# A change to a kernel

A Trainium2 kernel in raw Bass. Each change is traced through the code before it is run; then its result is given, and at the end why.

## The inputs

From the reference program:

~~~python
kernel_name = 'mk_recurrent_d2_jaxref_r8_56ee85'
~~~

The reference program's inputs, by name, type and shape:

~~~text
L0_attn_x: float32 [4, 1024, 128]
L0_attn_Wq: float32 [128, 128]
L0_attn_Wk: float32 [128, 128]
L0_attn_Wv: float32 [128, 128]
L0_attn_Wproj: float32 [128, 128]
L0_attn_lq1: float32 [8]
L0_attn_lk1: float32 [8]
L0_attn_lq2: float32 [8]
L0_attn_lk2: float32 [8]
L0_ffn_w_gate: float32 [352, 128]
L0_ffn_w_up: float32 [352, 128]
L0_ffn_w_down: float32 [128, 352]
L1_attn_Wq: float32 [128, 128]
L1_attn_Wk: float32 [128, 128]
L1_attn_Wv: float32 [128, 128]
L1_attn_Wo: float32 [128, 128]
L1_attn_norm_const: float32 [1, 16, 1, 1]
L1_ffn_wg: float32 [8, 128]
L1_ffn_w1: float32 [8, 256, 128]
L1_ffn_w3: float32 [8, 256, 128]
L1_ffn_w2: float32 [8, 128, 256]
~~~

## The kernel

This version passes the check below. Parts that the changes do not touch are left out, as marked.

~~~python
import math
from contextlib import ExitStack, contextmanager
import numpy as np
import concourse.bass as bass
from concourse import mybir
F32 = mybir.dt.float32
F16 = mybir.dt.float16
U32 = mybir.dt.uint32
ALU = mybir.AluOpType
ACT = mybir.ActivationFunctionType
AX = mybir.AxisListType
ds = bass.ds
P = 128
BATCH, T, C = 4, 1024, 128
TILES = BATCH * T // P
GT = 4
GROUPS = TILES // GT
GN = GT * P
HEADS0 = 8
SUB = 2 * HEADS0
HD = 8
QUADS = 4
PAIRS = QUADS // 2
RB = P // QUADS
KB = T // P
QC = 512
NQC = T // QC
INNER = 352
BLK = 16
ICH = [(0, 128), (128, 128), (256, 96)]
HEADS1 = 16
EXPERTS, EI = 8, 256
TB = T // P
FIRST, EARLIER = BATCH - 1, BATCH - 2
# ... lines 35 to 41 stand in the diff
HELD = ((EARLIER * 2 * T - EXPERTS * (P - 1) + P - 1) // P) // BODY
WHOLE = ((FIRST * 2 * T - EXPERTS * (P - 1) + P - 1) // P) // TRIO
PARTS = 4
PARTS_OF = PARTS * EXPERTS
LISTS = (0, HELD * BODY, BODIES * BODY)
# ... lines 47 to 53 stand in the diff
LN_EPS = 1e-5
FP4_SLOPE = 2.0 ** 22 / 6.0
FP4_BASE = 2.0 ** 22 * 4.0 / 3.0
FP4_SHRINK = 1.0 - 2.0 ** -22
class Memory:
    pass
def bcast(ap, axis, n):
    wide = ap.unsqueeze(axis)
    shape = list(wide.shape)
    shape[axis] = n
    return wide.broadcast_to(shape)
def once(eng, sem, count):
    if not (isinstance(count, int) and count <= 0):
        eng.wait_ge(sem, count)
@contextmanager
def phase(nc, label, carried=()):
    sems = list(carried)
    with ExitStack() as ctx:
        def sb(name, cols, dt=F32):
            return ctx.enter_context(nc.sbuf_tensor(f"{label}_{name}", [P, cols], dt))[:, :]
        def bank(name, banks=1, dt=F32):
            return ctx.enter_context(nc.psum_tensor(f"{label}_{name}", [P, banks * (512 if dt == F32 else 1024)], dt))[:, :]
        def sem(name):
            sems.append(nc.alloc_semaphore(name=f"{label}_{name}"))
            return sems[-1]
        yield sb, bank, sem
        nc.clear_and_free_semaphores(sems)
        nc.all_engine_barrier()
def load_x(eng, io, m, b, start=0, end=KB):
    src = io["L0_attn_x"].rearrange("b (t p) c -> b p t c", p=P)[b]
    dst = m.x[:, b * T:(b + 1) * T].rearrange("p (t c) -> p t c", c=C)
    return eng.dma_start(dst[:, start:end], src[:, start:end])
def project_phase(nc, io, m):
    with phase(nc, "project") as (sb, bank, sem), ExitStack() as ctx:
        HQK = 2 * SUB
        stats, moments = sb("stats", GT * 6), sb("moments", GT * 2)
        sdev, rstd, pad, warm = sb("sdev", GT), sb("rstd", GT), sb("pad", 1), sb("root_loaded", 1)
        xn = [sb(f"xn{i}", GN) for i in range(2)]
        xn_t = [sb(f"xn_t{i}", GN) for i in range(2)]
        sq = sb("qk_square", GT * HQK * HD)
        ssum, sroot, rrms = sb("qk_sum", GT * HQK), sb("qk_root", GT * HQK), sb("qk_rrms", GT * HQK)
        qcos, qsin = sb("qk_cos", GT * HQK * HD), sb("qk_sin", GT * HQK * HD)
        rot, unit = ([sb(f"{what}_{n}", GT * SUB * HD) for n in "qk"] for what in ("rotated", "unit"))
        parts = [[sb(f"parts_{n}{i}", GT * SUB * RB, F16) for n in "qk"] for i in range(2)]
        ps_xt = bank("ps_xt")
        ps_qkv = bank("ps_qkv", 4)
        ps_turn = [bank(f"ps_turn{i}", 1, F16) for i in range(2)]
        FP4 = 6 * P + INNER
        fp4_power, fp4_ratio = sb("fp4_power", FP4), sb("fp4_ratio", FP4)
        fp4_amax, fp4_scale, fp4_inverse = (sb(f"fp4_{n}", FP4 // BLK) for n in ("amax", "scale", "inverse"))
        ps_w = bank("ps_w")
        fp4_step = [sem(f"fp4_step{i}") for i in range(8)]
        w_turned, w_kept = sem("w_turned"), [sem(f"w_kept{j}") for j in range(3)]
        x_in, fp4_in = [sem(f"x_in{b}") for b in range(1, BATCH)], sem("fp4_in")
        x_first, att_in, rope_in, small_in = [sem(f"x_first{i}") for i in range(2)], sem("att_in"), sem("rope_in"), sem("small_in")
# ... lines 109 to 112 left out
        for gu in range(2):
            jobs.append([(fp4_ratio[0:r, (3 * gu + i) * P:(3 * gu + i + 1) * P], r, P) for i, (_, r) in enumerate(ICH)])
# ... lines 115 to 126 left out
        rotated, unit_made = ([sem(f"{what}_{n}") for n in "qk"] for what in ("rotated", "unit_made"))
# ... lines 128 to 131 left out
        qk_psum = qkv4[:, :, 0:2 * C].rearrange("p t (h d) -> p t h d", d=HD)
# ... lines 133 to 139 left out
        def run(eng, body, after=lambda u: None):
# ... lines 141 to 151 left out
        def qk_home(group, q):
            g, odd = group
            dst = m.qk[:, ds((g - odd) * (QUADS * T) + q * 2 * T, 2 * T)].rearrange("p (w n) -> p w n", w=2)
            return dst[:, :, odd * GN:(odd + 1) * GN], ps_turn[q % 2].rearrange("p (w n) -> p w n", w=2)
        LAST_GROUP = (GROUPS - 1, (GROUPS - 1) % 2)
        def first_products(group):
            return group is not None and isinstance(group[0], int) and group[0] == 0
        block = ctx.enter_context(nc.Block())
        @block.vector
        def _(dve):
# ... lines 162 to 185 left out
            def statistics(group):
                g, odd = group
                once(dve, normed, g)
                if isinstance(g, int) and g < 2:
                    dve.wait_ge(x_first[g], 16)
                if isinstance(g, int) and g == 2:
                    for seq in range(1, BATCH):
                        dve.wait_ge(x_in[seq - 1], 16)
                for j in range(GT):
                    ins = nc.vector.bn_stats(stats[:, 6 * j:6 * j + 6], m.x[:, ds(g * GN + j * P, P)])
# ... lines 196 to 201 left out
            def normalise(group):
# ... lines 203 to 208 left out
                for j in range(GT):
                    ins = nc.vector.tensor_scalar(xn[odd][:, j * P:(j + 1) * P], m.x[:, ds(g * GN + j * P, P)],
# ... lines 211 to 218 left out
            def turn_half(group, h):
                g, odd = group
                tiles = slice(h * GT // 2, (h + 1) * GT // 2)
                if h == 0 and isinstance(g, int) and g == 0:
# ... lines 223 to 265 left out
            def after(u):
# ... lines 267 to 276 left out
                if u == GROUPS:
# ... lines 278 to 282 left out
                    for i, (_, r) in enumerate(ICH):
# ... lines 284 to 293 left out
        def _(sp):
# ... lines 295 to 306 left out
            with sp.Fori(0, GROUPS // 2) as it:
                for half in range(2):
                    sp.wait_ge(normed, 2 * it + half + 1)
                    sp.dma_start(m.xn[:, ds((2 * it + half) * GN, GN)], xn[half]).then_inc(xn_saved[half], 16)
# ... lines 311 to 314 left out
        def _(pool):
# ... lines 316 to 335 left out
            nc.gpsimd.affine_select(out=m.ident, in_=m.ident, compare_op=ALU.not_equal, fill=1.0, base=0,
                                    pattern=[[-1, P]], channel_multiplier=1).then_inc(ident_made, 1)
            heads = m.block_mask.rearrange("p (h d) -> p h d", d=HD)
            nc.gpsimd.affine_select(out=heads, in_=heads, compare_op=ALU.is_ge, fill=0.0, base=0,
                                    pattern=[[-HD, HEADS1], [0, HD]], channel_multiplier=1).then_inc(const_made, 1)
            pool.wait_ge(const_made, 3)
            nc.gpsimd.affine_select(out=heads, in_=heads, compare_op=ALU.is_ge, fill=0.0, base=HD - 1,
                                    pattern=[[HD, HEADS1], [0, HD]], channel_multiplier=-1)
            run(pool, body)
        @block.scalar
        def _(act):
# ... lines 347 to 350 left out
            def square(group, h):
# ... lines 352 to 354 left out
                nc.scalar.activation(sq.rearrange("p (t c) -> p t c", t=GT)[:, tiles], qkv4[:, tiles, 0:2 * C],
                                     ACT.Square).then_inc(squared, 1)
                dst = m.v[:, ds((g - odd) * (T // 2), T)].rearrange("p (w t d) -> p t w d", w=PAIRS, d=C // PAIRS)
                nc.scalar.activation(dst[:, odd * GT + h * GT // 2:odd * GT + (h + 1) * GT // 2],
                                     qkv4[:, tiles, 2 * C:3 * C].rearrange("p t (w d) -> p t w d", d=C // PAIRS),
# ... lines 360 to 425 left out
        def _(pe):
            def stay_awake(n):
                for _ in range(n):
# ... lines 429 to 441 left out
            def body(a, b, c, d):
                if b:
                    g, odd = b
                    if isinstance(g, int) and g == 0:
                        pe.wait_ge(v_centred, 1)
                    pe.wait_ge(xt_kept, g + 1)
                    for h in range(2):
                        once(pe, half_turned[h], g)
                        once(pe, v_kept[h], g)
                        for j in range(h * GT // 2, (h + 1) * GT // 2):
                            ins = nc.tensor.matmul(qkv4[:, j, 0:3 * C], xn_t[odd][:, j * P:(j + 1) * P],
                                                   m.att_w[:, 0:3 * C], start=True, stop=True)
                        ins.then_inc(qkv_made[h], 1)
                if d:
                    g, odd = d
                    if isinstance(g, int) and g == 0:
# ... lines 458 to 480 left out
            def turn_weights(j):
                at = 0
                for src, rows, cols in jobs[j]:
                    ins = nc.tensor.transpose(ps_of[j][0:cols, at:at + rows], src, m.ident[0:rows, 0:rows])
                    at += rows
# ... lines 486 to 488 left out
            for _ in range(4):
# ... lines 490 to 536 left out
def attention_phase(nc, io, m):
    with phase(nc, "attend") as (sb, bank, sem), ExitStack() as ctx:
# ... lines 539 to 562 left out
        zeros = sb("zeros", ROW)
        ring = [bank(f"ring{i}", 2) for i in range(3)]
# ... lines 565 to 570 left out
        s_made, exp_made = ([[sem(f"{n}{k}_{p}") for p in range(2)] for k in range(NU)] for n in ("s_made", "exp_made"))
# ... lines 572 to 612 left out
        def _(sp):
# ... lines 614 to 617 left out
            def clear(a):
                sp.dma_start(blank[ds(a, 1)].rearrange("a p r c -> (a p) r c"), bcast(zeros, 1, BLANK)).then_inc(slots_blank, 16)
            sp.wait_ge(zero_made, 1)
            with sp.Fori(1, ITER - 1) as it:
                for slot in range(2):
                    sp.wait_ge(s_made[NU - 1][1], 2 * it + slot + 1)
                    sp.dma_start(qk_slot[slot], m.qk[:, ds((2 * it + slot + 2) * 2 * T, 2 * T)]).then_inc(qk_staged[slot], 16)
# ... lines 625 to 630 left out
        def _(pool):
            def stage_v(it, slot):
                src = m.v[:, ds(it * AO, AO)].rearrange("p (j h d) -> p j h d", h=QUADS, d=2 * HD)
# ... lines 634 to 639 left out
            def mask(it, k):
                slot, u = divmod(k, NU)
                for pair in range(2):
                    pool.wait_ge(exp_made[u][pair], 2 * it + slot + 1)
                    pool.sem_inc(mask_go, 1)
                    for _, _, at, _ in UNITS[u][1]:
                        edge = probs(k, pair)[:, :, at:at + P]
                        ins = nc.gpsimd.affine_select(out=edge, in_=edge, compare_op=ALU.is_ge, fill=0.0, base=0,
                                                      pattern=[[0, 2], [1, P]], channel_multiplier=-1)
                    ins.then_inc(masked[u], 1)
            def square_heads(it):
                once(pool, head_var_made, it)
                pool.wait_ge(o_joined[NQC - 1], it + 1)
                ao = m.ao[:, ds(it * AO, AO)]
# ... lines 654 to 686 left out
        def _(act):
# ... lines 688 to 703 left out
            def place(it, n):
# ... lines 705 to 710 left out
                if (i := at_tile(n, DOWN + 1, 0)) is not None:
                    act.wait_ge(down_made, 4 * it + i + 1)
                    nc.scalar.activation(ty, ps_f[:, 0:P], ACT.Tanh, scale=0.25).then_inc(ty_made, 1)
                    if isinstance(it, int) and it == ITER - 1 and i >= GT - 2:
# ... lines 715 to 717 left out
        def _(dve):
            def divide_o(it, slot, qc):
# ... lines 720 to 725 left out
                if slot == 1:
                    dve.wait_ge(o_divided[qc], 2 * it + 2)
                    both = m.ao[:, ds(it * AO + qc * NOB * 2 * HD, NOB * 2 * HD)].rearrange("p (c d) -> p c d", d=2 * HD)
                    nc.vector.tensor_tensor(both, dst, o_scaled[qc].rearrange("p (c d) -> p c d", d=2 * HD),
                                            ALU.add).then_inc(o_joined[qc], 1)
            def round_x(it, part):
                ins = fp4_part(nc, dve, part, m.xn[:, ds(it * GN, GN)], x_buf, xq, 1e-12, xq_step, it + 2)
# ... lines 733 to 748 left out
            def place(it, n):
# ... lines 750 to 755 left out
                if isinstance(it, int) and it == 0:
# ... lines 757 to 780 left out
                if (i := at_tile(n, DOWN + 1, 2)) is not None:
                    dve.wait_ge(ty_made, 4 * it + i + 1)
                    nc.vector.scalar_tensor_tensor(out=m.g0[:, ds(it * GN + i * P, P)], in0=ty, scalar=1.0, in1=ps_f[:, 0:P],
# ... lines 784 to 786 left out
                for part, (step, tick) in enumerate(((6, 3), (7, 0), (8, 0), (11, 3), (12, 0), (16, 3), (18, 0))):
                    if n == 4 * step + tick and not (isinstance(it, int) and it == ITER - 1):
# ... lines 789 to 791 left out
                if isinstance(it, int) and it == ITER - 1 and n == FIRST_REC:
                    dve.wait_ge(first_dev_made, 1)
                    nc.vector.reciprocal(first_rec, first_dev).then_inc(first_rec_made, 1)
                if n == LATE:
                    if isinstance(it, int) and it == ITER - 1:
# ... lines 797 to 799 left out
                    nc.vector.tensor_reduce(m.head_var[:, ds(it * NH, NH)], head_sq.rearrange("p (n d) -> p n d", d=2 * HD),
# ... lines 801 to 808 left out
        def _(pe):
            def wait_free(it, *use):
# ... lines 811 to 814 left out
                if user[0] == "x":
                    if not (isinstance(it, int) and it == 0):
# ... lines 817 to 833 left out
            def stay_awake(n):
                for _ in range(n):
                    nc.tensor.matmul(ps_o[:, 0:P], m.ident, m.ident, start=True, stop=True)
            def scores(it, k, pair):
                slot, u = divmod(k, NU)
                qc, segs = UNITS[u]
                first = isinstance(it, int) and it == 0
# ... lines 841 to 845 left out
                for j, off, at, cols in segs:
                    for s in range(2):
                        rows = slice(RB * (2 * pair + s), RB * (2 * pair + s + 1))
                        ins = nc.tensor.matmul(dst[:, s * QC + at:s * QC + at + cols], qk[rows, T + j * P:T + (j + 1) * P],
                                               qk[rows, qc * QC + off:(qc + 1) * QC], start=True, stop=True)
# ... lines 851 to 871 left out
            def gate(it, i):
                first = isinstance(it, int) and it == 0
# ... lines 874 to 880 left out
            def turn_hidden(it, i):
                if isinstance(it, int) and it == 0 and i == 0:
# ... lines 883 to 894 left out
            def place(it, n):
                k, tick = divmod(n, 4)
                first = isinstance(it, int) and it == 0
# ... lines 898 to 921 left out
            for _ in range(14):
# ... lines 923 to 927 left out
def load_tile(sp, m, s, t):
    return copy_tile(sp, m, s, sp.value_load(m.tile_place[0:1, ds(t, 1)], min_val=0, max_val=PLACES - 1))
def copy_tile(sp, m, s, place):
    src = m.slots.rearrange("(n p) c -> n p c", p=P)[ds(place, 1)].rearrange("a p c -> (a p) c")
    return sp.dma_start(m.x_pairs[s // TRIO][:, s % TRIO * ROW:(s % TRIO + 1) * ROW], src)
def scatter_rows(pool, m, rows, scattered):
    for t, c in rows:
        u, j = divmod(t, TB)
        pool.indirect_dma_start(m.slots, bass.IndirectOffsetOnAxis(m.slot_index[u][c][:, j:j + 1], 0),
                                m.rows[c][:, t * ROW:(t + 1) * ROW], None).then_inc(scattered, 16)
def linear_stage(nc, io, m, sb, bank, sem):
# ... lines 939 to 947 left out
    qk_sq = sb("qk_square", HT * 2 * C)
    qk = sb("qk1", TB * 2 * C)
# ... lines 950 to 954 left out
    order, logit, rest = (sb(n, LG) for n in ("expert_order", "logits", "logits_rest"))
# ... lines 956 to 958 left out
    before, earlier = sb("tokens_before", P), sb("parts_before", PARTS_OF * PARTS_OF)
    before16, ones16 = sb("tokens_before16", P, F16), sb("ones16", P, F16)
    tile_no, tile_nof = sb("tile_number_int", LIST, U32), sb("tile_number", LIST)
    own_no, own_nof = sb("own_number_int", 2, U32), sb("own_number", 2)
    tile_sel, tile_exp = sb("tile_select", 2 * PARTS_OF), sb("tile_expert", BODIES * BODY)
# ... lines 964 to 968 left out
    base = sb("part_base", PARTS_OF + 1)
    lead = [sb("lead", EXPERTS * EXPERTS), xt]
    tile_off = sb("tile_offset", LIST)
    digit, word, carry = sb("digit", BODIES * BODY), sb("body_word", BODIES), sb("carried_word", BODIES)
    after = sb("next_expert", BODIES, U32)
# ... lines 974 to 983 left out
    row_marked = sem("row_marked")
# ... lines 985 to 990 left out
    lists_made, counted, tile_offs = sem("lists_made"), sem("counted"), sem("tile_offs")
# ... lines 992 to 1003 left out
    qk_tile = qk.rearrange("p (t c) -> p t c", c=2 * C)
    batch = lambda x, u: x[:, u * T:(u + 1) * T]
    row = lambda c, t: m.rows[c][:, t * ROW:(t + 1) * ROW]
    token = lambda t: m.rows[0][:, t * ROW:t * ROW + C]
    lead_of = lambda c: m.rows[c].rearrange("p (t c) -> p t c", c=ROW)[:, :, C + 1]
# ... lines 1009 to 1013 left out
    def sync(sp):
# ... lines 1015 to 1017 left out
        rows = [m.rows[c].rearrange("p (t c) -> p t c", c=ROW) for c in range(2)]
        for u in range(BATCH):
# ... lines 1020 to 1023 left out
            sp.dma_start(rows[1][:, u * TB:(u + 1) * TB, 0:C],
                         rows[0][:, u * TB:(u + 1) * TB, 0:C]).then_inc(row_copied, 16)
    def vector(dve):
# ... lines 1027 to 1107 left out
        def norm_qk(u, part):
# ... lines 1109 to 1115 left out
            nc.vector.scalar_tensor_tensor(out=dst, in0=bcast(nrec.rearrange("p (t h) -> p t h", t=HT), 3, HD), scalar=1e12,
                                           in1=bank_pair(part)[:, :, 0:2 * C].rearrange("p t (h d) -> p t h d", d=HD),
# ... lines 1118 to 1151 left out
        def lead_parts(g):
# ... lines 1153 to 1155 left out
            next(nc.vector.tensor_tensor(base[:, 0:B].rearrange("p (s e) -> p s e", e=EXPERTS),
                                         until[:, 0:B].rearrange("p (s e) -> p s e", e=EXPERTS),
                                         bcast(first_base, 1, B // EXPERTS), ALU.add), g, 2)
            nc.vector.tensor_tensor(jump[:, 0:V], base[:, 1:V + 1], base[:, 0:V], ALU.subtract)
# ... lines 1160 to 1191 left out
        by_body = tile_exp.rearrange("p (b s) -> p b s", s=BODY)
# ... lines 1193 to 1195 left out
        def spell_words(g):
            lo, hi = LISTS[g] // BODY, LISTS[g + 1] // BODY
# ... lines 1198 to 1201 left out
            word_step(nc.vector.tensor_tensor(carry[:, lo:hi], by_body[:, lo:hi, BODY - 2], by_body[:, lo:hi, BODY - 1], ALU.add), g, 2)
            word_step(nc.vector.tensor_scalar(word[:, lo:hi], word[:, lo:hi], float(EXPERTS ** 2), None, ALU.mult), g, 3)
        def spell_bodies(g):
            lo, hi = LISTS[g] // BODY, LISTS[g + 1] // BODY
            one, last = max(lo, 1), max(lo - 1, 0)
            word_step(nc.vector.scalar_tensor_tensor(out=word[:, one:hi], in0=carry[:, one - 1:hi - 1],
                                                     scalar=float(EXPERTS) ** (2 - BODY), in1=word[:, one:hi],
# ... lines 1209 to 1211 left out
            word_step(nc.vector.tensor_scalar(after[:, last:hi - 1], after[:, last:hi - 1], 3 * (BODY + 2), None,
# ... lines 1213 to 1241 left out
        for i in range(BODY):
            nc.vector.memset(digit.rearrange("p (b s) -> p b s", s=BODY)[:, :, i], float(EXPERTS ** i))
# ... lines 1244 to 1248 left out
        nc.vector.memset(base[:, PARTS_OF:PARTS_OF + 1], float(EXPERTS * ROOM))
# ... lines 1250 to 1258 left out
        nc.vector.tensor_copy(own_nof, own_no)
        nc.vector.tensor_copy(tile_nof, tile_no).then_inc(const_made, 1)
        dve.wait_ge(const_made, 5)
        dve.wait_ge(ones_made, 1)
        def turn(u, heads=True, tokens=True, result=True):
            first_choice(u)
            if result:
                mask_kv(u - 1)
            second_logits(u)
            norm_sums(u, 0)
            second_choice(u)
            norm_qk(u, 0)
            if tokens:
                gate(u + 1)
            norm_sums(u, 1)
            if not tokens:
                count_first()
                lead_parts(0)
                end_parts(0)
                code_tiles(0)
            norm_qk(u, 1)
            norm_sums(u, 2)
            if tokens:
                stat(u + 1)
            if not tokens:
                place_tiles(0)
            norm_qk(u, 2)
            if tokens:
                norm_terms(u + 1)
            norm_sums(u, 3)
            if not tokens:
                spell_words(0)
            if u >= EARLIER:
                hold(u - EARLIER)
            place_pairs(u)
            if tokens:
                norm_end(u + 1)
            norm_qk(u, 3)
            if heads:
                turn_heads(u + 2)
        run(dve, turn)
        spell_bodies(0)
        mask_kv(FIRST)
        return list_rest
    def gpsimd(pool):
        def scatter(u, part):
            paced_by, count = [(index_made, u + 1), (qk_normed[3], u + 1), (kv_masked, u + 1), (nsum_made[0], u + 2),
                               (qk_normed[0], u + 2), (nsum_made[1], u + 2), (qk_normed[1], u + 2),
                               (nsum_made[2], u + 2)][part]
            pool.wait_ge(paced_by, count)
            pool.wait_ge(row_copied, 16 * (u + 1))
            pool.wait_ge(index_made, u + 1)
            pool.sem_inc(scatter_go, 1)
            pairs = [(u * TB + part, c) for c in range(2)]
            scatter_rows(pool, m, pairs, scattered[u])
# ... lines 1314 to 1319 stand in the diff
        nc.gpsimd.iota(own_no, pattern=[[SQUARE, 2]], base=0, channel_multiplier=1).then_inc(numbers_made, 1)
        pool.wait_ge(const_made, 2)
        nc.gpsimd.affine_select(out=before, in_=before, compare_op=ALU.is_ge, fill=0.0, base=-1,
                                pattern=[[1, P]], channel_multiplier=-1).then_inc(const_made, 1)
        parts = earlier.rearrange("p (a b) -> p a b", b=PARTS_OF)
        nc.gpsimd.affine_select(out=parts, in_=parts, compare_op=ALU.is_ge, fill=0.0, base=-1,
                                pattern=[[1, PARTS_OF], [-1, PARTS_OF]], channel_multiplier=0).then_inc(const_made, 1)
        def heads_ready(u):
            pool.wait_ge(hrstd_made, u)
            normalise_heads(nc.gpsimd, m, u, hrstd[:, u * NH:(u + 1) * NH], y[u - 1]).then_inc(head_normed, 1)
        def turn(u, heads=True, tokens=True, result=True):
            if u >= 1:
                for part in range(TB):
# ... lines 1333 to 1339 stand in the diff
    def scalar(act):
        def dev(u):
            act.wait_ge(mom_made, u + 1)
            nc.scalar.activation(sdev, moments.rearrange("p (t k) -> p t k", k=2)[:, :, 1], ACT.Sqrt,
                                 bias=m.eps_ln[:, 0:1]).then_inc(sdev_made, 1)
        def norm(u):
            act.wait_ge(shift_made, u + 1)
            for h in range(2 if u else 1):
                for j in half(h)[:TB if h == 0 else TB // 2 - SHARE]:
                    ins = nc.scalar.activation(token(u * TB + j), m.x[:, u * T + j * P:u * T + (j + 1) * P], ACT.Identity,
                                               bias=shift[:, j:j + 1], scale=rstd[:, j:j + 1])
                ins.then_inc(normed[h], 1)
        def keep_x(u, h):
            cols = slice(h * T // 2, (h + 1) * T // 2)
            act.wait_ge(x_turned[h], u + 1)
            nc.scalar.activation(xt[:, cols], ps_f[:, cols], ACT.Copy).then_inc(xt_kept[h], 1)
        def square_qk(u, part):
            act.wait_ge(qkv_made[part], u + 1)
            if part >= 1:
                act.wait_ge(nsum_made[part - 1], u + 1)
            else:
                once(act, nsum_made[QKV - 1], u)
            nc.scalar.activation(qk_sq.rearrange("p (t c) -> p t c", t=HT), bank_pair(part)[:, :, 0:2 * C],
                                 ACT.Square).then_inc(qk_squared[part], 1)
            nc.scalar.activation(v[:, part * HT * P:(part + 1) * HT * P].rearrange("p (t c) -> p t c", t=HT),
                                 bank_pair(part)[:, :, 2 * C:3 * C], ACT.Copy).then_inc(v_kept[part], 1)
        def root_qk(u, part):
            act.wait_ge(nsum_made[part], u + 1)
            nc.scalar.activation(nroot, nsum, ACT.Sqrt).then_inc(nroot_made[part], 1)
        def keep_kvo(u):
            act.wait_ge(kvo_made, u + 1)
            nc.scalar.activation(kvo, ps_b[:, P:2 * P], ACT.Copy).then_inc(kvo_kept, 1)
        def keep_q(u):
            act.wait_ge(q_turned, u + 1)
            nc.scalar.activation(q_t, ps_b, ACT.Copy).then_inc(qt_kept, 1)
        def keep_s(u):
            act.wait_ge(s_made, u + 1)
            nc.scalar.activation(batch(m.s1, u), ps_b, ACT.Copy).then_inc(s_kept, 1)
        nc.scalar.activation(hdev, m.head_var, ACT.Sqrt, bias=m.eps_head[:, 0:1],
                             scale=HEAD_SCALE).then_inc(hdev_made, 1)
        dev(0), norm(0), keep_x(0, 0), keep_x(0, 1), square_qk(0, 0), root_qk(0, 0)
        def turn(u, heads=True, tokens=True, result=True):
            square_qk(u, 1)
            root_qk(u, 1)
            if result:
                keep_s(u - 1)
            square_qk(u, 2)
            root_qk(u, 2)
            if tokens:
                dev(u + 1)
            square_qk(u, 3)
            if tokens:
                norm(u + 1)
            root_qk(u, 3)
            if tokens:
# ... lines 1395 to 1410 left out
    def tensor(pe):
        def stay_awake(n):
            for _ in range(n):
# ... lines 1414 to 1443 left out
        def project_qkv(u, part):
# ... lines 1445 to 1448 left out
            for j in range(HT):
                tile = part * HT + j
                ins = nc.tensor.matmul(bank_pair(part)[:, j, 0:3 * C], xt[:, tile * P:(tile + 1) * P], m.att_w[:, 4 * P:7 * P],
# ... lines 1452 to 1465 left out
        def multiply_kv(u, part):
# ... lines 1467 to 1473 left out
            for j in range(part * HT, (part + 1) * HT):
                ins = nc.tensor.matmul(ps_b[:, 0:P], v[:, j * P:(j + 1) * P], qk_tile[:, j, C:2 * C],
# ... lines 1476 to 1478 left out
        def turn_q(u):
            pe.wait_ge(kvo_kept, u + 1)
            pe.wait_ge(route, routed(u, 13))
            for j in range(TB):
                ins = nc.tensor.transpose(ps_b[:, j * P:(j + 1) * P], qk_tile[:, j, 0:C], m.ident)
# ... lines 1484 to 1486 left out
            nc.tensor.matmul(ps_b[:, P:2 * P], kv, m.att_w[:, 7 * P:8 * P], start=True, stop=True).then_inc(kvo_made, 1)
        def attend(u):
            pe.wait_ge(qt_kept, u + 1)
            for j in range(TB):
                ins = nc.tensor.matmul(ps_b[:, j * P:(j + 1) * P], q_t[:, j * P:(j + 1) * P], kvo, start=True, stop=True)
            ins.then_inc(s_made, 1)
        project(0)
        for _ in range(24):
            nc.tensor.matmul(ps_b[:, 512:512 + P], m.ident, m.ident, start=True, stop=True)
        turn_x(0)
        route_logits(0), project_qkv(0, 0)
        def turn(u, heads=True, tokens=True, result=True):
            if tokens:
                project(u + 1)
            project_qkv(u, 1)
            if result:
                attend(u - 1)
            project_qkv(u, 2)
            count_ranks(u)
            project_qkv(u, 3)
            for part in range(QKV - 1):
                multiply_kv(u, part)
            if tokens:
                turn_x(u + 1)
                route_logits(u + 1)
            multiply_kv(u, QKV - 1)
            if tokens:
                project_qkv(u + 1, 0)
                stay_awake(2)
                multiply_kvo(u)
                stay_awake(3)
                turn_q(u)
        def last(what):
            if what == "multiplied":
                multiply_kvo(FIRST)
            if what == "turned":
                turn_q(FIRST)
            if what == "attended":
                attend(FIRST)
        run(pe, turn)
        return last
    stage = Memory()
    stage.sync, stage.vector, stage.gpsimd, stage.scalar, stage.tensor = sync, vector, gpsimd, scalar, tensor
    stage.lists_made, stage.words_made, stage.scattered, stage.w_loaded, stage.s_kept = (
        lists_made, words_made, scattered, w_loaded, s_kept)
    stage.wide = [*y, prod]
    stage.long = [qk, xt, v]
    stage.banks = [ps_c[:, i * 512:(i + 1) * 512] for i in range(4)] + [ps_f[:, 512:], ps_f[:, 0:512], ps_b[:, 0:512], ps_b[:, 512:]]
    return stage
def expert_stage(nc, io, out, m, L, sb, bank, sem):
    SB, APART = BODY, 2
    TT = 4
    HANDS, LINE = TILES // TT, 4
    AMID = 2
    EARLY = HELD - 1
# ... lines 1542 to 1552 stand in the diff
    res = cut(m.g0, 0, (HANDS, TT * P))
    ps_h, ps_x = L.banks[0:3], L.banks[3:5]
    ps_y = L.banks[5:7]
    spare_made = sem("spare_made")
    share_made, weight_made = ([sem(f"{n}{i}") for i in range(2)] for n in ("share_made", "weight_made"))
    x_loaded = [sem(f"x_loaded{i}") for i in range(2)]
    x_turned = [sem(f"x_turned{i}") for i in range(SB)]
    xt_kept, w_kept, h_made, silu_made, a_made, y_made, y_kept = (
        sem(n) for n in (
            "xt_kept", "w_kept", "h_made", "silu_made", "a_made", "y_made", "y_kept"))
    goal_kept, goal_set, y_sent = ([sem(f"{n}{i}") for i in range(2)] for n in ("goal_kept", "goal_set", "y_sent"))
    res_made = [sem(f"res_made{k}") for k in range(HANDS)]
    y_loaded, summed, ty_made, scaled, stored = (
        [sem(f"{n}{k}") for k in range(LINE)] for n in (
            "y_loaded", "summed", "ty_made", "scaled", "stored"))
    send_go = sem("send_go")
    y_v = m.outputs[SPARE:SPARE + 2 * BATCH * T].rearrange("(n p) c -> p n c", p=P)
    out_v = out.rearrange("b (t p) c -> p (b t) c", p=P)
    by_tile = lambda x: x.rearrange("p (t c) -> p t c", c=C)
    x_tile = lambda s: x_in[s // TRIO][:, s % TRIO * ROW:s % TRIO * ROW + C]
    choice = lambda k, w: y_in[k % LINE].rearrange("p (t w c) -> p t w c", w=2, c=C)[:, :, w]
    tile = lambda x, k, j: x[k % LINE][:, j * P:(j + 1) * P]
# ... lines 1575 to 1580 stand in the diff
        def expert(i):
            if i not in known:
                known[i] = (word >> (3 * i)) & (EXPERTS - 1)
            return known[i]
        return expert
    def run(eng, pairs, rest, apart=1, listed=HELD - 1, known=lambda: None):
        pairs(0, first=True)
        for b in range(1, apart):
            pairs(b)
        if apart < listed:
            with eng.Fori(apart, listed) as b:
                pairs(b)
        known()
        with eng.Fori(listed, BODIES - AMID) as b:
            pairs(b)
        for n in range(AMID):
            b = BODIES - AMID + n
            kept = pairs(b, end=b == BODIES - 1, part=n)
        rest(BODIES - 1, kept)
    def hand_at(part, s, late):
        k, rest = divmod(BODY * part + s - late, 2) if part is not None else (-1, 0)
        return k if rest == 0 and 0 <= k < 2 * AMID else None
    ends = range(2 * AMID, HANDS)
    WITHIN = 2 * AMID - 1
    def sync(sp):
        def load_next(b, of=(0, 1)):
            for i in of:
                places = [sp.value_load(m.tile_place[0:1, ds(BODY * (b + 1) + s, 1)], min_val=0, max_val=PLACES - 1)
                          for s in range(TRIO * i, TRIO * i + TRIO)]
                sp.wait_ge(x_turned[TRIO * i + TRIO - 1], b + 1)
                sp.wait_ge(goal_kept[i], b + 1)
                sp.wait_ge(share_made[i], b + 1)
                for j in range(TRIO):
                    copy_tile(sp, m, TRIO * i + j, places[j]).then_inc(x_loaded[i], 16)
        def load_y(k):
            once(sp, summed[k % LINE], k // LINE)
            sp.dma_start(by_tile(y_in[k % LINE]), y_v[:, 2 * k * TT:2 * (k + 1) * TT]).then_inc(y_loaded[k % LINE], 16)
        def store(k):
            sp.wait_ge(res_made[k], 1)
            sp.dma_start(out_v[:, k * TT:(k + 1) * TT], by_tile(res[k])).then_inc(stored[k % LINE], 16)
        OLD = SEEN // BODY
        def rows_of(u):
            sp.wait_ge(L.scattered[u], 16 * 2 * TB)
        for u in range(EARLIER):
            rows_of(u)
        sp.wait_ge(L.lists_made, 1)
        for s in range(BODY):
            load_tile(sp, m, s, s).then_inc(x_loaded[s // TRIO], 16)
        load_next(0)
        with sp.Fori(1, HELD - 1) as b:
            load_next(b)
        sp.wait_ge(L.lists_made, 2)
        rows_of(EARLIER)
        with sp.Fori(HELD - 1, WHOLE // 2 - 1) as b:
            load_next(b)
        load_next(WHOLE // 2 - 1, of=(0,))
        rows_of(FIRST)
        load_next(WHOLE // 2 - 1, of=(1,))
        with sp.Fori(WHOLE // 2, OLD + 1) as b:
            load_next(b)
        load_next(OLD + 1, of=(0,))
        for i in range(2):
            sp.wait_ge(y_sent[i], 16 * TRIO * ((-(-SEEN // TRIO) + 1 - i) // 2))
        load_y(0)
        load_next(OLD + 1, of=(1,))
        for k in range(1, 2 * AMID + 2):
            load_y(k)
        for k in range(2 * AMID - 1):
            store(k)
        for i in range(2):
            sp.wait_ge(y_sent[i], 16 * TRIO * BODIES)
        load_y(6), load_y(7)
        for k in range(2 * AMID - 1, HANDS):
            store(k)
        for i in range(2):
            sp.wait_ge(x_loaded[i], 16 * TRIO * BODIES)
        for k in range(LINE):
# ... lines 1658 to 1672 stand in the diff
            for i in range(2):
                n = 2 * b + i
                scatter_rows(pool, m, later[n * len(later) // (2 * EARLY):(n + 1) * len(later) // (2 * EARLY)], L.scattered[FIRST])
                send(b, i)
        with pool.Fori(EARLY, BODIES - 1) as b:
            for i in range(2):
                send(b, i)
        for i in range(2):
            send(BODIES - 1, i)
    def vector(dve, list_rest):
        def activate(b, s):
            c = s % 3
            dve.wait_ge(silu_made, nth(b, s))
            nc.vector.tensor_tensor(act_e[c], silu[c], ps_h[c][:, EI:2 * EI], ALU.mult).then_inc(a_made, 1)
        def keep_goal(b, i):
            dve.wait_ge(x_loaded[i], 16 * TRIO * (b + 1))
            nc.vector.tensor_tensor(goal[:, ds(BODY * b + TRIO * i, TRIO)],
                                    x_in[i].bitcast(U32).rearrange("p (j c) -> p j c", c=ROW)[:, :, C],
                                    spare[:, TRIO * i:TRIO * (i + 1)], ALU.max).then_inc(goal_kept[i], 1)
        def weigh(b, i):
            dve.wait_ge(share_made[i], b + 1)
            nc.vector.tensor_scalar(weight[i], share[i], 1.0, None, ALU.add).then_inc(weight_made[i], 1)
        def keep_y(b, s):
# ... lines 1696 to 1707 stand in the diff
            nc.vector.tensor_tensor(by_tile(y_sum[k % LINE]), choice(k, 0), choice(k, 1), ALU.add).then_inc(summed[k % LINE], 1)
        def finish(k):
            dve.wait_ge(ty_made[k % LINE], k // LINE + 1)
            nc.vector.tensor_tensor(res[k], ty[k % LINE], tokens(m.s1, k), ALU.mult).then_inc(scaled[k % LINE], 1)
            dve.wait_ge(scaled[k % LINE], k // LINE + 1)
            nc.vector.tensor_tensor(res[k], res[k], tokens(m.x, k), ALU.add).then_inc(res_made[k], 1)
        def pairs(b, first=False, end=False, part=None):
            for s in range(SB):
                if s % TRIO == 0:
                    keep_goal(b, s // TRIO)
                activate(b, s)
                if isinstance(b, int) and b < APART:
                    list_rest(b, s)
                if s % TRIO == 1:
                    weigh(b, s // TRIO)
                if s >= 2:
                    keep_y(b, s - 2)
                elif not first:
                    keep_y(b - 1, SB + s - 2)
                if (k := hand_at(part, s, 4)) is not None and k < WITHIN:
                    sum_choices(k)
                if (k := hand_at(part, s, 6)) is not None and k < WITHIN - 1:
                    finish(k)
        def rest(b, kept):
            for s in (SB - 2, SB - 1):
                keep_y(b, s)
            sum_choices(WITHIN)
            finish(WITHIN - 1)
            for k in ends[:2]:
                sum_choices(k)
            for k in (WITHIN, *ends[:2]):
                finish(k)
            for k in ends[2:]:
                sum_choices(k)
            for k in ends[2:]:
                finish(k)
        dve.wait_ge(spare_made, 1)
        run(dve, pairs, rest, apart=APART)
    def scalar(act, last):
        def keep_x(b, s):
            act.wait_ge(x_turned[s], b + 1)
            nc.scalar.activation(x_t[s % 3], ps_x[s % 2][:, 0:P], ACT.Copy).then_inc(xt_kept, 1)
        def keep_w(b, s, expert):
            once(act, h_made, nth(b, s - 3))
            nc.scalar.activation(w_now[s % 3], m.w13[:, ds(expert * (2 * EI), 2 * EI)], ACT.Copy).then_inc(w_kept, 1)
        def share_out(b, i):
            act.wait_ge(x_loaded[i], 16 * TRIO * (b + 1))
            once(act, weight_made[i], b)
            nc.scalar.activation(share[i], x_in[i].rearrange("p (j c) -> p j c", c=ROW)[:, :, C + 1], ACT.Tanh,
                                 scale=0.5).then_inc(share_made[i], 1)
        def gate(k):
            act.wait_ge(summed[k % LINE], k // LINE + 1)
            nc.scalar.activation(ty[k % LINE], y_sum[k % LINE], ACT.Silu, scale=0.5).then_inc(ty_made[k % LINE], 1)
        def pairs(b, first=False, end=False, part=None):
            expert = experts(act, b)
            for s in range(SB):
                if s % TRIO == 0:
                    share_out(b, s // TRIO)
                act.wait_ge(h_made, nth(b, s))
                nc.scalar.activation(silu[s % 3], ps_h[s % 3][:, 0:EI], ACT.Silu).then_inc(silu_made, 1)
# ... lines 1768 to 1788 left out
        act.wait_ge(L.w_loaded, 32)
        act.wait_ge(L.words_made, WORD_STEPS)
# ... lines 1791 to 1795 left out
        run(act, pairs, rest, listed=HELD - 2, known=lambda: act.wait_ge(L.words_made, 2 * WORD_STEPS))
    def tensor(pe, last):
        def turn_x(b, s):
            if s % TRIO == 0:
                pe.wait_ge(x_loaded[s // TRIO], 16 * TRIO * (b + 1))
# ... lines 1801 to 1810 left out
        def down(b, s, expert):
            pe.wait_ge(a_made, nth(b, s))
            once(pe, y_kept, nth(b, s - 2))
            for c in range(2):
                ins = nc.tensor.matmul(ps_y[s % 2][:, 0:P], act_e[s % 3][:, c * P:(c + 1) * P],
                                       m.w2[:, ds(expert * EI + c * P, P)], start=c == 0, stop=c == 1)
            ins.then_inc(y_made, 1)
        def pairs(b, first=False, end=False, part=None):
            expert = experts(pe, b)
            for s in range(SB):
# ... lines 1821 to 1830 left out
                if first and s == 3:
                    pe.wait_ge(L.s_kept, BATCH)
# ... lines 1833 to 1846 left out
        pe.wait_ge(L.w_loaded, 32)
        pe.wait_ge(L.words_made, WORD_STEPS)
        run(pe, pairs, rest, known=lambda: pe.wait_ge(L.words_made, 2 * WORD_STEPS))
# ... lines 1850 to 1853 left out
def routed_phase(nc, io, out, m):
    with phase(nc, "routed") as (sb, bank, sem), ExitStack() as ctx:
        def named(make, stage):
            return lambda name, *rest: make(f"{stage}_{name}", *rest)
        L = linear_stage(nc, io, m, *(named(f, "linear") for f in (sb, bank, sem)))
        E = expert_stage(nc, io, out, m, L, *(named(f, "expert") for f in (sb, bank, sem)))
        block = ctx.enter_context(nc.Block())
        @block.sync
        def _(sp):
            L.sync(sp)
            E.sync(sp)
        @block.vector
        def _(dve):
            list_rest = L.vector(dve)
            E.vector(dve, list_rest)
        @block.gpsimd
        def _(pool):
            E.prepare(pool)
            L.gpsimd(pool)
            E.gpsimd(pool)
        @block.scalar
        def _(act):
            last = L.scalar(act)
            E.scalar(act, last)
        @block.tensor
        def _(pe):
            last = L.tensor(pe)
            E.tensor(pe, last)
def build(nc, io, out):
    with ExitStack() as ctx:
        def sb(name, cols, dt=F32, ctx=ctx):
            return ctx.enter_context(nc.sbuf_tensor(name, [P, cols], dt))[:, :]
        m = Memory()
        m.slots = nc.dram_tensor("slots", (PLACES * P, ROW), F32, kind="Internal").ap()
        m.outputs = nc.dram_tensor("expert_outputs", (SPARE + 2 * BATCH * T, C), F32, kind="Internal").ap()
# ... lines 1889 to 1905 left out
        m.w13, m.w2, m.wg = sb("w13", EXPERTS * 2 * EI), sb("w2", EXPERTS * EI), sb("wg", EXPERTS)
        m.s1 = sb("attn1_out", BATCH * T)
        m.rows = [sb(f"rows{c}", TILES * ROW) for c in range(2)]
        m.slot_index = [[sb(f"slot_index{u}_{c}", TB, U32) for c in range(2)] for u in range(BATCH)]
        m.tile_place = sb("tile_place", BODIES * BODY, U32)
        m.x_pairs = [sb(f"x_pairs{i}", TRIO * ROW) for i in range(2)]
        m.body_experts = sb("body_experts", BODIES, U32)
# ... lines 1913 to 1922 left out
def laid_out(given):
    subs = [given[n].reshape(PAIRS, QUADS, 2, HD, C).transpose(0, 2, 1, 3, 4).reshape(C, C).T
            for n in ("L0_attn_Wq", "L0_attn_Wk")]
    proj = given["L0_attn_Wproj"].T.reshape(PAIRS, QUADS, 2 * HD, C).transpose(1, 0, 2, 3).reshape(C, C)
    att = [*subs, given["L0_attn_Wv"].T, proj, *(given[n].T for n in ("L1_attn_Wq", "L1_attn_Wk", "L1_attn_Wv", "L1_attn_Wo"))]
    up = np.concatenate([given["L1_ffn_w1"], given["L1_ffn_w3"]], axis=1)
    down = given["L1_ffn_w2"].reshape(EXPERTS, C, EI // P, P)
    return {"att_w_laid": np.concatenate(att, axis=1), "w13_laid": up.transpose(2, 0, 1).reshape(C, EXPERTS * 2 * EI),
            "w2_laid": down.transpose(3, 0, 2, 1).reshape(P, EXPERTS * EI), "wg_laid": given["L1_ffn_wg"].T}
def kernel(**inputs):
# ... lines 1933 to 1943 left out
    for name, a in arrays.items():
        io[name] = nc.dram_tensor(name, a.shape, F32, kind="ExternalInput").ap()
    out = nc.dram_tensor("out", (BATCH, T, C), F32, kind="ExternalOutput").ap()
    build(nc, io, out)
    return run_bass_kernel_spmd(nc, [arrays], core_ids=[0]).results[0]["out"]
~~~

## The check

Each version is built for the chip and then run in the instruction-level simulator with its race detector on. The run must end, and the outputs must be finite and agree with the reference within bounds. A version can fail by a data race, a semaphore race, a deadlock, NaN or inf, wrong values, a read of memory that it has not written, or a refusal by the build. The simulator fills memory that was never written with NaN and refuses most reads of bytes that still belong to an earlier tile.

## Change 1, to the kernel above

~~~diff
--- before.py
+++ after.py
@@ -35,7 +35,7 @@
 ROOM = BATCH * TB
 PLACES = EXPERTS * (ROOM + 1)
 SEEN = (FIRST * 2 * T + EXPERTS * (P - 1)) // P
-ROW = C + 2
+ROW = C + 8
 BODY = 6
 TRIO = BODY // 2
 BODIES = -(-((BATCH * 2 * T + EXPERTS * (P - 1)) // P) // BODY)
@@ -47,7 +47,7 @@
 LIST = LISTS[2] - LISTS[1]
 SOON = 5
 BLANK = 11
-SPARE = BODY * P
+SPARE = 2 * BODY * P
 ROUND_MAGIC = 1.5 * 2.0 ** 23
 LAMBDA_INIT = 0.8 - 0.6 * math.exp(-0.3 * 4)
 RMS_EPS = float(np.finfo(np.float32).eps)
@@ -1314,6 +1314,7 @@
         for c in range(2):
             nc.gpsimd.iota(m.rows[c].bitcast(U32).rearrange("p (t c) -> p t c", c=ROW)[:, :, C], pattern=[[2 * P, TILES]],
                            base=SPARE + c * P, channel_multiplier=1).then_inc(row_marked, 1)
+            nc.gpsimd.memset(m.rows[c].rearrange("p (t c) -> p t c", c=ROW)[:, :, C + 2:ROW], 0.0).then_inc(row_marked, 1)
         nc.gpsimd.memset(before, 1.0).then_inc(const_made, 1)
         nc.gpsimd.memset(earlier, 1.0).then_inc(const_made, 1)
         nc.gpsimd.iota(tile_no, pattern=[[1, LIST]], base=0, channel_multiplier=0)
@@ -1333,7 +1334,7 @@
                     scatter(u - 1, part)
         for u in range(1, BATCH):
             heads_ready(u)
-        pool.wait_ge(row_marked, 2)
+        pool.wait_ge(row_marked, 4)
         run(pool, turn)
         pool.wait_ge(row_copied, 16 * BATCH)
         pool.wait_ge(index_made, BATCH)
@@ -1542,11 +1543,12 @@
     share, weight = ([sb(f"{n}{i}", TRIO) for i in range(2)] for n in ("share", "weight"))
     x_in = m.x_pairs
     cut = lambda x, at, n: [x[:, at + i * n[1]:at + (i + 1) * n[1]] for i in range(n[0])]
-    _, silu, act_e, y_out = (cut(x, 0, (3, EI)) if n == 3 else cut(x, 0, (2, TRIO * P)) for x, n in zip(L.wide, (3, 3, 3, 2)))
+    y_last, silu, act_e, y_out = (cut(x, 0, (3, EI)) if n == 3 else cut(x, 0, (2, TRIO * P)) for x, n in zip(L.wide, (2, 3, 3, 2)))
+    y_out = [*y_out, *y_last]
     w_now = cut(m.y_t, 0, (2, 2 * EI)) + cut(m.att_w, 0, (1, 2 * EI))
     x_t = cut(L.wide[2], 3 * EI, (2, P)) + cut(L.wide[3], 2 * TRIO * P, (1, P))
-    goal, spare = sb("goal", BODIES * BODY, U32), sb("spare_row", BODY, U32)
-    goal_now = [sb(f"goal_now{i}", TRIO, U32) for i in range(2)]
+    goal, spare = sb("goal", BODIES * BODY, U32), sb("spare_row", 2 * BODY, U32)
+    goal_now = [sb(f"goal_now{i}", TRIO, U32) for i in range(4)]
     y_in = cut(m.ao, 0, (LINE, 2 * TT * P))
     y_sum = cut(L.long[0], 0, (LINE, TT * P))
     ty = cut(L.long[1], 0, (LINE // 2, TT * P)) + cut(L.long[2], 0, (LINE // 2, TT * P))
@@ -1575,6 +1577,10 @@
     tokens = lambda x, k: x[:, k * TT * P:(k + 1) * TT * P]
     def nth(b, s):
         return SB * b + s + 1
+    def spare_of(b, i):
+        return spare[:, TRIO * (hold_of(b, i)):TRIO * (hold_of(b, i) + 1)]
+    def hold_of(b, i):
+        return i + 2 if isinstance(b, int) and b == BODIES - 1 else i
     def experts(eng, b):
         word = eng.value_load(m.body_experts[0:1, ds(b, 1)], min_val=0, max_val=EXPERTS ** (SB + 3) - 1)
         known = {}
@@ -1658,15 +1664,15 @@
             sp.wait_ge(y_loaded[k], 16 * HANDS // LINE)
             sp.wait_ge(stored[k], 16 * HANDS // LINE)
     def prepare(pool):
-        nc.gpsimd.iota(spare, pattern=[[P, BODY]], base=0, channel_multiplier=1).then_inc(spare_made, 1)
+        nc.gpsimd.iota(spare, pattern=[[P, 2 * BODY]], base=0, channel_multiplier=1).then_inc(spare_made, 1)
     def gpsimd(pool):
         def send(b, i):
             pool.wait_ge(goal_set[i], b + 1)
             for j in range(TRIO):
                 pool.wait_ge(y_kept, nth(b, TRIO * i + j))
                 pool.sem_inc(send_go, 1)
-                pool.indirect_dma_start(m.outputs, bass.IndirectOffsetOnAxis(goal_now[i][:, j:j + 1], 0),
-                                        y_out[i][:, j * P:(j + 1) * P], None).then_inc(y_sent[i], 16)
+                pool.indirect_dma_start(m.outputs, bass.IndirectOffsetOnAxis(goal_now[hold_of(b, i)][:, j:j + 1], 0),
+                                        y_out[hold_of(b, i)][:, j * P:(j + 1) * P], None).then_inc(y_sent[i], 16)
         scatter_rows(pool, m, [(FIRST * TB + j, c) for j in range(SOON) for c in range(2)], L.scattered[FIRST])
         later = [(t, c) for t in range(FIRST * TB + SOON, TILES) for c in range(2)]
         for b in range(EARLY):
@@ -1696,12 +1702,13 @@
             dve.wait_ge(y_made, nth(b, s))
             if s % TRIO == 0:
                 i = s // TRIO
-                once(dve, y_sent[i], 16 * TRIO * b)
+                if hold_of(b, i) == i:
+                    once(dve, y_sent[i], 16 * TRIO * b)
                 dve.wait_ge(goal_kept[i], b + 1)
-                nc.vector.tensor_tensor(goal_now[i], goal[:, ds(BODY * b + TRIO * i, TRIO)], spare[:, TRIO * i:TRIO * (i + 1)],
+                nc.vector.tensor_tensor(goal_now[hold_of(b, i)], goal[:, ds(BODY * b + TRIO * i, TRIO)], spare_of(b, i),
                                         ALU.max).then_inc(goal_set[i], 1)
             dve.wait_ge(weight_made[s // TRIO], b + 1)
-            nc.vector.tensor_scalar(y_out[s // TRIO][:, s % TRIO * P:(s % TRIO + 1) * P], ps_y[s % 2][:, 0:P],
+            nc.vector.tensor_scalar(y_out[hold_of(b, s // TRIO)][:, s % TRIO * P:(s % TRIO + 1) * P], ps_y[s % 2][:, 0:P],
                                     weight[s // TRIO][:, s % TRIO:s % TRIO + 1], None, ALU.mult).then_inc(y_kept, 1)
         def sum_choices(k):
             dve.wait_ge(y_loaded[k % LINE], 16 * (k // LINE + 1))
~~~

### Trace

1. The hunks in order.
   - `ROW`: 130 to 136. Touches `m.rows`, `m.x_pairs`, `m.slots`, `zeros`.
   - `SPARE`: 768 to 1536. Touches the row numbers, the size of `m.outputs` and `y_v`.
   - New Pool memset of columns C+2..ROW in both `m.rows`, each incrementing `row_marked`. The Pool wait goes from 2 to 4.
   - `y_last` is cut from `L.wide[0]`, and `y_out` grows to four buffers. `spare` gets 12 columns, `goal_now` four tiles.
   - `spare_of` and `hold_of` are added.
   - The `spare` iota covers 12 columns. `send` reads `goal_now` and `y_out` by `hold_of`.
   - `keep_y` skips its `y_sent` wait in the last body and writes by `hold_of`.

2. Constants. SEEN = (6144+1016)//128 = 55. 9208//128 = 71, so BODIES = 12. TRIO = 3, AMID = 2. The last body is b = 11, reached as a Python int on DVE (`b = BODIES - AMID + n`, n = 1) and on Pool (`send(BODIES - 1, i)`). Register loops stop at b = 9 on DVE and b = 10 on Pool, where `isinstance(b, int)` is false and `hold_of` gives i. DVE's body 10 is an int but is not 11, so it also gives i. Both sides choose alike.

3. Row pitch. Does every reader follow? `copy_tile` uses ROW on both sides. `x_tile`, `keep_goal` (`c=ROW`, column C), `share_out` (column C+1), `lead_of`, `row`, `token` and `scatter_rows` all use ROW. The three destination slices of `x_pairs` together are 3*136 = 408 columns, equal to its allocation. The clearing DMA sends `bcast(zeros, 1, BLANK)` with `zeros` of ROW columns; the view `blank` is in left-out lines.

4. Pads. Each scatter now sends 136 columns, so columns 130..135 must be written first. The memset view is [128, 32, 6] in SBUF on Pool, which is legal there. It is disjoint from the iota (column 128), the lead column (129), ACT's token columns 0..127 and SP's copy of 0:C. Four increments arrive (iota and memset for c = 0 and 1), and `pool.wait_ge(row_marked, 4)` stands before `run(pool, turn)`, hence before every scatter. Loaded tiles therefore carry written pads wherever a row was scattered. No other printed wait uses `row_marked`.

5. The memset's neighbours on Pool are iotas and memsets of other bytes. Q7 cores may run apart between instructions, but none of these reads what another wrote.

6. Row numbers. Real rows start at `base=SPARE + c * P`, so at least 1536. `spare` holds s*128+p for s in 0..11, at most 1535. A max with `spare` therefore leaves a real row unchanged. Values stay under 9728, exact in fp32. `m.outputs` has SPARE + 8192 rows, and the largest index is 1536+8191, in range. `y_v` starts at SPARE, which matches.

7. Blank rows in the last body. `keep_goal` stores max(0, spare[3i..]), at most 767. `keep_y(11, 0)` then takes the max with `spare[:, 6:9]`, and `keep_y(11, 3)` with `spare[:, 9:12]`. That gives 768..1535. Body 10's blanks use 0..767. Overlapping sends of bodies 10 and 11 write different spare rows. Real rows are one per token and choice; how unused tiles get their place is left out, but halves 0 and 1 already overlap under the old waits.

8. Buffers in the last body. Could DVE overwrite `y_out` while body 10's DMA reads it? Body 11 writes `y_out[2]` and `y_out[3]`, and `goal_now[2]` and `goal_now[3]`, which no earlier body touches. `keep_y(10, 4)` and `keep_y(10, 5)`, traced inside pairs(11), write `y_out[1]`, body 10's own buffer. `rest` calls keep_y(11, 4) and keep_y(11, 5), giving `y_out[3]`, columns 128..383. Pool's j = 1, 2 for i = 1 read the same columns after `y_kept` 71 and 72.

9. `y_last`. `L.wide = [*y, prod]`. `heads_ready` writes y[0..2], so wide[0] = y[0]. The cut is 2*384 = 768 columns. `x_t` cuts wide[2] up to 1024, and all y share one list, so the width suffices unless the hidden allocation differs per entry. Old code discarded this cut as `_`, and no printed expert buffer lies in it. Its old content is batch 1's heads, written by Pool and consumed in the linear stage. DVE's first write waits for `y_made` 67. PE increments that after its linear work in program order, and PE's matmuls finish in order. Pool's write precedes DVE's use through `head_normed`. The hidden lines might use it as scratch for `list_rest`, but that runs on DVE in b < 2 only.

10. `y_sent` counts. DVE waits 48*b up to b = 10, so 480. SP waits 48*((19+1-i)//2), which is 480 for i = 0 and 432 for i = 1, then 576 finally. Can body 11's increments satisfy 480 early? Body 10's sends need `goal_set[i]` 11, set only after DVE saw `y_sent[i]` at 480. Body 11's sends are later still. So 480 can only mean bodies 0..9, and 432 only 0..8. Mixed increments from bodies 10 and 11 meet only the full 576. The Trainium skill's DMA page warns that two in-flight DMAs sharing a semaphore can pass a partial threshold; no partial threshold remains here.

11. Does the removed wait carry another order? It held back DVE before body 11. DVE's later work writes `y_sum`, `res` (`m.g0`) and `goal`, none read by sends. `weight` is DVE's own. `sum_choices` keeps `y_loaded`. `load_y(6)` and `load_y(7)` come after both 576 waits. `load_y(1..5)` reads tiles of the first three batches, in rows that bodies 10 and 11 do not write, as before. `goal_set` can reach 12 while Pool waits for 11, but body 10's `goal_now[i]` stays untouched.

12. Deadlock. DVE has one wait fewer. Pool's waits `goal_set` 12 and `y_kept` 67..72 are all incremented. `spare_made` is still incremented once and waited for 1.

13. Space. Growth is 2*32*6*4 = 1536 bytes for `m.rows`, 2*3*6*4 = 144 for `x_pairs`, 24 for `zeros`, 24 for `spare` and 24 for `goal_now`, before padding. That is under 2 KiB; the total cannot be formed since allocations are left out. It remains the main unknown.

14. Weighing. No printed line shows a fault. The riskiest new access is the last body's scatter into `m.outputs` beside body 10's; it is closed by `spare_of` with columns 6..11 and by the separate `goal_now` and `y_out`. The threshold risk is closed by the 480 wait before body 10. The forecast is a pass, with a small chance of a space refusal.

Verdict before the run: it passes the check (chance of passing: 83 in 100).

### Result

The version passed the check.

## Why change 1 passed

A near version failed with a data race:

~~~text
RaceCondition: Single-core race (core 0)
WRITE(expert_outputs) without proper synchronization with prior op WRITE(expert_outputs) that updates routed_expert_y_sent1 to 496, but this WRITE only waited on routed_expert_y_sent1 >= 480 since its last clear or decrement (32 increments before that are not counted). Both are SDMA packets (numbered per (queue, engine) ring, over the whole run, in the order their producers registered them): prior is packet #127 on SWDGE queue 0 (qPoolDynamic) engine 14; current is packet #133 on SWDGE queue 0 (qPoolDynamic) engine 14: same ring (engine 14), but no packet from #127 up to (not including) #133 c [cut]
[cut]
~~~

From that version to this one:

~~~diff
--- before.py
+++ after.py
@@ -48,5 +48,5 @@
 SOON = 5
 BLANK = 11
-SPARE = BODY * P
+SPARE = 2 * BODY * P
 ROUND_MAGIC = 1.5 * 2.0 ** 23
 LAMBDA_INIT = 0.8 - 0.6 * math.exp(-0.3 * 4)
@@ -1548,5 +1548,5 @@
     w_now = cut(m.y_t, 0, (2, 2 * EI)) + cut(m.att_w, 0, (1, 2 * EI))
     x_t = cut(L.wide[2], 3 * EI, (2, P)) + cut(L.wide[3], 2 * TRIO * P, (1, P))
-    goal, spare = sb("goal", BODIES * BODY, U32), sb("spare_row", BODY, U32)
+    goal, spare = sb("goal", BODIES * BODY, U32), sb("spare_row", 2 * BODY, U32)
     goal_now = [sb(f"goal_now{i}", TRIO, U32) for i in range(4)]
     y_in = cut(m.ao, 0, (LINE, 2 * TT * P))
@@ -1578,4 +1578,6 @@
     def nth(b, s):
         return SB * b + s + 1
+    def spare_of(b, i):
+        return spare[:, TRIO * (hold_of(b, i)):TRIO * (hold_of(b, i) + 1)]
     def hold_of(b, i):
         return i + 2 if isinstance(b, int) and b == BODIES - 1 else i
@@ -1663,5 +1665,5 @@
             sp.wait_ge(stored[k], 16 * HANDS // LINE)
     def prepare(pool):
-        nc.gpsimd.iota(spare, pattern=[[P, BODY]], base=0, channel_multiplier=1).then_inc(spare_made, 1)
+        nc.gpsimd.iota(spare, pattern=[[P, 2 * BODY]], base=0, channel_multiplier=1).then_inc(spare_made, 1)
     def gpsimd(pool):
         def send(b, i):
@@ -1704,5 +1706,5 @@
                     once(dve, y_sent[i], 16 * TRIO * b)
                 dve.wait_ge(goal_kept[i], b + 1)
-                nc.vector.tensor_tensor(goal_now[hold_of(b, i)], goal[:, ds(BODY * b + TRIO * i, TRIO)], spare[:, TRIO * i:TRIO * (i + 1)],
+                nc.vector.tensor_tensor(goal_now[hold_of(b, i)], goal[:, ds(BODY * b + TRIO * i, TRIO)], spare_of(b, i),
                                         ALU.max).then_inc(goal_set[i], 1)
             dve.wait_ge(weight_made[s // TRIO], b + 1)
~~~

The easiest place to break is the last body's scatter. For `b == BODIES - 1` (11), `keep_y` skips the wait `once(dve, y_sent[i], 16 * TRIO * b)`, which would have been 528. Body 11's sends can therefore be in flight beside body 10's. `hold_of` separates the sources, and `spare_of` separates the destinations of blank rows: body 10 uses at most rows 0..767, body 11 at least 768..1535. Real rows start at `base=SPARE + c * P`, 1536 or more, so the max leaves them unchanged.

The near version had the separate buffers but took `spare[:, TRIO * i:TRIO * (i + 1)]` in both bodies. Blank rows of half 1 then went to 384..767 twice. Its message fits: the prior write raises `routed_expert_y_sent1` to 496, which is 480 + 16, body 10's first send of half 1. The later write had only waited for 480. The bodies are not named; likely the later one is body 11's first send of half 1, six sends on, matching #127 and #133 if each send is one packet on that ring.

The deciding rule is the message's: unordered writes to the same bytes are a race. The DMA page agrees that only the completion semaphore orders two DMAs. In the kernel before the change, the 528 wait gave that order.

On a chip. No chip run of this version is shown, and a pass in the simulator leaves that open.

The trace in hindsight. The forecast was right. Step 7 decided it, with steps 2 and 8 for the choice of body and the source buffers. One slip: step 12 says "DVE has one wait fewer"; body 11 skips two, one for each `i`, 528 each. The conclusion about deadlock stands. Recounts hold: BODIES 12, SEEN 55, waits 480 and 432, `y_kept` 67..72, largest row 9727. Steps 3 (`blank`), 9 (width and other users of `y`) and 13 (space total) rested on left-out lines. The pass settles for the checker that the kernel fits and that these accesses raise no error. Step 7 also left open how unused tiles get their place; the near version's race indicates, though the message does not name it, that blank rows do meet in bodies 10 and 11.

To carry over. When a completion wait between two indirect scatters is dropped because the source buffers were doubled, check the destination rows too, including dummy rows that nobody reads: they need a disjoint range per in-flight group, and where, as here, a max with the dummy row picks the destination, the real rows must start above it.
